# A change to a kernel

A Trainium2 kernel in raw Bass. Each change is traced through the code before it is run; then its result is given, and at the end why.

## The kernel

This version passes the check below. Parts that the changes do not touch are left out, as marked.

~~~python
from contextlib import ExitStack
import concourse.bass as bass
from concourse import mybir
F32 = mybir.dt.float32
F16 = mybir.dt.float16
BF16 = mybir.dt.bfloat16
U32 = mybir.dt.uint32
ALU = mybir.AluOpType
ACT = mybir.ActivationFunctionType
P = 128
QUAD = 32
LN_EPS = 1e-5
SUM_EPS = 1e-5
SLOPE = 0.01
def gnn_kernel(nc, x, adj, W_sa, a_sa, W_g, b_g, Wa, ba, Wb, bb, W1, b1, out):
    N, D = x.shape
    PAIRS = -(-N // (2 * P))
    TILES = 2 * PAIRS
    QN = TILES * QUAD
    HALVES = D // P
    LAST = PAIRS - 1
    RING = 8
    LAG = 6
    ONE, G0, T0, HIW = D, D + 2, 2 * D + 2, 2 * D + 4
    LOW = 2 * D + 2
    GROUPS = [(0, 2), (2, 4), (4, 8), (8, PAIRS)]
    BATCHES = [(0, 1), (1, 2), (2, 3), (3, 4), (4, 5), (5, 7), (7, 9), (9, PAIRS)]
    CHUNKS = [(0, 6), (6, PAIRS)]
    SPREAD = [(1, 7), (7, PAIRS)]
    NC = len(CHUNKS)
    ORDER = [LAST - 1, LAST] + list(range(LAST - 1))
    def chunk_of(u):
        return [c for c, (a, b) in enumerate(CHUNKS) if a <= u < b][0]
    def batch_of(i):
        return [n for n, (a, b) in enumerate(BATCHES) if a <= i < b][0]
    def group_of(i):
        return [g for g, (a, b) in enumerate(GROUPS) if a <= i < b][0]
    with ExitStack() as ctx:
        def sb(name, shape, dt=F32):
            return ctx.enter_context(nc.sbuf_tensor(name, shape, dt))
        def ps(name, banks=1):
            return ctx.enter_context(nc.psum_tensor(name, [P, banks * 512], F32))
        def sem(name):
            return ctx.enter_context(nc.semaphore(name))
        sl_store = nc.dram_tensor("sl_store", [PAIRS, 2 * P], F32, kind="Internal").ap()
        adjT_store = nc.dram_tensor("adjT_store", [PAIRS, P, PAIRS * 256], U32, kind="Internal").ap()
        xs = sb("xs", [P, TILES, D])
        HI = sb("HI", [P, TILES, HIW], F16)
        LO = sb("LO", [P, TILES, LOW], F16)
# ... lines 50 to 52 left out
        adjT = [sb(f"adjT{k}", [P, PAIRS, 2, P, 2], BF16) for k in range(2)]
        Z = sb("Z", [P, RING, 2, 2 * P])
        E2 = sb("E2", [P, RING, 2, 2 * P], BF16)
        srw = sb("srw", [P, TILES, 6])
        sr99 = sb("sr99", [P, TILES])
        sr01 = sb("sr01", [P, TILES])
        el = sb("el", [P, TILES])
        bst = sb("bst", [P, 2, 2, 6])
        mv = sb("mv", [P, PAIRS, 2, 2])
        ve = sb("ve", [P, PAIRS, 2])
        rstd = sb("rstd", [P, PAIRS, 2])
        nmr = sb("nmr", [P, PAIRS, 2])
        unused = sb("unused", [P, 1])
        halfs = sb("halfs", [P, PAIRS, 2])
        epss = sb("epss", [P, PAIRS, 2])
        hf = sb("hf", [P, 2, 2, D])
        hTx = sb("hTx", [P, 2, 2, HALVES, 2 * P], F16)
        hfx = sb("hfx", [P, 2, HALVES, 2, P], F16)
        ident = sb("ident", [P, P])
        w6 = sb("w6", [P, 6, HALVES])
        w6rest = sb("w6rest", [P, 6, HALVES])
        w6s = sb("w6s", [P, HALVES, 18], BF16)
        bias2 = sb("bias2", [P, 2])
        nbias = sb("nbias", [P, 2])
        wrows = sb("wrows", [8, P])
# ... lines 78 to 85 left out
        wh = sb("wh", [P, HALVES, 2 * D], F16)
        wl = sb("wl", [P, HALVES, 2 * D], F16)
# ... lines 88 to 107 left out
        hTh, hTl = hTx[:, :, 0], hTx[:, :, 1]
# ... lines 109 to 124 left out
        dn = accA[1]
        def bank(t, e):
            return t[:, 512 * e:512 * e + 512]
        x_in = [sem(f"x_in{g}") for g in range(len(GROUPS))]
# ... lines 129 to 135 left out
        w1_in = sem("w1_in")
        bias_in = sem("bias_in")
        rep_in = sem("rep_in")
        pads = sem("pads")
        padrow = sem("padrow")
        consts = sem("consts")
        id0 = sem("id0")
        wprep = sem("wprep")
        nbias_ok = sem("nbias_ok")
        bnr = sem("bnr")
        stats = sem("stats")
        vplus = sem("vplus")
        rstd_ok = sem("rstd_ok")
        nmr_ok = sem("nmr_ok")
        bnr1 = sem("bnr1")
        stats1 = sem("stats1")
        vplus1 = sem("vplus1")
        rstd1_ok = sem("rstd1_ok")
        nmr1_ok = sem("nmr1_ok")
        hf_ok = sem("hf_ok")
        hT_ps = sem("hT_ps")
        hTh_ok = sem("hTh_ok")
        hTl_ok = sem("hTl_ok")
        proj = sem("proj")
        srw_ok = sem("srw_ok")
        sr99_ok = sem("sr99_ok")
        diag_ok = sem("diag_ok")
# ... lines 163 to 165 left out
        sl_in = [sem(f"sl_in{g}") for g in range(len(SPREAD))]
        el_ok = sem("el_ok")
        dn_ps = sem("dn_ps")
        hi_ok = sem("hi_ok")
        lo_ok = sem("lo_ok")
        th_ok = sem("th_ok")
        tc_ok = sem("tc_ok")
        wabs_ok = sem("wabs_ok")
# ... lines 174 to 177 left out
        whi_ok = sem("whi_ok")
        wlo_ok = sem("wlo_ok")
# ... lines 180 to 238 left out
        def x_count(g):
            return 16 * (4 if g < len(GROUPS) - 1 else 6)
        def adj_count(m, c):
            return 16 * (4 * (m + 1) if m < LAST else 4 * LAST + 12)
        def out_count(k, b):
            return 16 * sum({LAST: 3, LAST - 2: 2}.get(ORDER[j], 1) for j in range(k + 1) if j % 2 == b)
        block = ctx.enter_context(nc.Block())
        @block.sync
        def _(sp):
# ... lines 248 to 257 left out
            def spread_left(g):
                a, b = SPREAD[g]
                sp.wait_ge(srw_ok, b)
                sp.dma_start(bass.AP(sl_store.tensor, 2 * P * a, [[1, P], [P, 2 * (b - a)]]), srw[:, 2 * a:2 * b, 3],
                             allow_slow_non_contiguous=True).then_inc(sl_out[g], 16)
                sp.wait_ge(sl_out[g], 16)
                sp.dma_start(slw[:, a:b], bass.AP(sl_store.tensor, 2 * P * a, [[0, P], [2 * P, b - a], [1, 2 * P]])
                             ).then_inc(sl_in[g], 16)
            def keep_adj(m):
                sp.wait_ge(tr_ok, NC * (m + 1))
                sp.dma_start(adjT_store[m], adjT[m % 2][:].rearrange("p u e i v -> p (u e i v)").bitcast(U32)
                             ).then_inc(stored[m % 2], 16)
# ... lines 270 to 275 left out
            def turn_rows1(m):
                sp.wait_ge(hf1l_ok, m + 1)
                if m >= 1:
                    sp.wait_ge(dn1_ps, m)
                sp.dma_start_transpose(hTx[:, 0].rearrange("p a h (e i) -> p (a h e) i", e=2),
                                       hfx[:].rearrange("p a h e d -> p (a h e d)")).then_inc(hT1_in, 16)
# ... lines 282 to 300 left out
        def _(pool):
            pool.memset(ident[:], 0.0).then_inc(id0, 1)
            pool.memset(ones[:], 1.0).then_inc(consts, 1)
            pool.memset(halfs[:], -0.5).then_inc(consts, 1)
            pool.memset(epss[:], LN_EPS).then_inc(consts, 1)
            pool.memset(HI[:, :, ONE:G0], 1.0).then_inc(consts, 1)
            pool.wait_ge(id0, 1)
            pool.affine_select(out=ident[:], in_=ident[:], compare_op=ALU.not_equal, fill=1.0, base=0,
                               pattern=[[-1, P]], channel_multiplier=1).then_inc(consts, 1)
            def load_adj(m, c):
                u0, u1 = CHUNKS[c]
# ... lines 312 to 316 left out
                for b in range(4):
                    w0, w1_ = 64 * u0, min(64 * u1, QN if b < 3 else QN - 1)
                    base = m * 64 * N + QN * b + w0
                    if m < LAST:
                        src = bass.AP(adj.tensor, base, [[2 * N, QUAD], [N, 2], [QN * N, 4], [1, w1_ - w0]])
                        pool.dma_start(stage[32 * b:32 * b + 32, :, :, w0:w1_], src).then_inc(adj_in[c], 16)
                        continue
                    for e, r0, r1, rows in ((0, 0, 4, QUAD), (1, 0, 3, QUAD), (1, 3, 4, QUAD - 1)):
                        src = bass.AP(adj.tensor, base + (e + r0 * QN) * N,
                                      [[2 * N, rows], [QN * N, r1 - r0], [1, w1_ - w0]])
                        pool.dma_start(stage[32 * b:32 * b + rows, e, r0:r1, w0:w1_], src).then_inc(adj_in[c], 16)
            def inv_stds(n):
                a, b = BATCHES[n]
                pool.wait_ge(stats, b)
                pool.tensor_tensor(ve[:, a:b], mv[:, a:b, :, 1], epss[:, 0:b - a], ALU.add).then_inc(vplus, 1)
                pool.wait_ge(vplus, n + 1)
                pool.tensor_tensor(rstd[:, a:b], ve[:, a:b], halfs[:, 0:b - a], ALU.pow).then_inc(rstd_ok, 1)
            def score_parts(i):
                pool.wait_ge(srw_ok, i + 1)
                tiles = slice(2 * i, 2 * i + 2)
                pool.tensor_scalar(sr99[:, tiles], srw[:, tiles, 0], 1.0 - SLOPE, None, ALU.mult).then_inc(sr99_ok, 1)
                pool.tensor_scalar(sr01[:, tiles], srw[:, tiles, 0], -SLOPE, None, ALU.mult).then_inc(sr99_ok, 1)
            def gate_columns(i):
                pool.wait_ge(srw_ok, i + 1)
                pool.wait_ge(winv_ok, 2)
                tiles = slice(2 * i, 2 * i + 2)
                if i >= 1:
                    pool.wait_ge(tc_ok, i)
                pool.tensor_scalar(tcol[:], srw[:, tiles, 4:6], winv[:, 2:3], None, ALU.mult).then_inc(tcol_ok, 1)
                pool.wait_ge(tcol_ok, i + 1)
                pool.tensor_copy(HI[:, tiles, T0:HIW], tcol[:]).then_inc(th_ok, 1)
                pool.wait_ge(th_ok, i + 1)
                pool.tensor_tensor(LO[:, tiles, 2 * D:LOW], tcol[:], HI[:, tiles, T0:HIW],
                                   ALU.subtract).then_inc(tc_ok, 1)
            def score_weight_parts():
                pool.wait_ge(wprep, 2 * HALVES)
                pool.wait_ge(w6_ok, 2)
                part = [w6s[:, :, 6 * j:6 * j + 6].rearrange("p h k -> p k h") for j in range(3)]
                pool.tensor_copy(part[0], w6[:]).then_inc(w6s_ok, 1)
                pool.wait_ge(w6s_ok, 1)
                pool.tensor_tensor(w6rest[:], w6[:], part[0], ALU.subtract).then_inc(w6r_ok, 1)
                pool.wait_ge(w6r_ok, 1)
                pool.tensor_copy(part[1], w6rest[:]).then_inc(w6s_ok, 1)
                pool.wait_ge(w6s_ok, 2)
                pool.tensor_tensor(part[2], w6rest[:], part[1], ALU.subtract).then_inc(w6s_ok, 1)
            pool.wait_ge(consts, 5)
            inv_stds(0)
            inv_stds(1)
# ... lines 365 to 369 left out
            pool.wait_ge(bias_in, 32)
            pool.tensor_scalar(nbias[:], bias2[:], -1.0, None, ALU.mult).then_inc(nbias_ok, 1)
            loads = {6: (1, 0), 7: (1, 1), 11: (2, 0), 12: (2, 1)}
            for s in range(PAIRS):
# ... lines 374 to 381 left out
            def with_bias(m):
                pool.wait_ge(gate_ok, m + 1)
                if m == 0:
                    pool.wait_ge(rep_in, 32)
                else:
                    pool.wait_ge(wx_ok, m)
                for e in range(2):
                    ins = pool.tensor_scalar(wm[:, e], bgrep[:], gate[:, e, 1:2], None, ALU.mult)
                ins.then_inc(bgb_ok, 1)
                pool.wait_ge(bgb_ok, m + 1)
                pool.wait_ge(ub_ok, 2 * m + 2)
                pool.tensor_tensor(wm[:], wm[:], ub[:], ALU.add).then_inc(bg_ok, 1)
            def residual(m):
                pool.wait_ge(wx_ok, m + 1)
                pool.tensor_scalar(wx[:], wx[:], 0.5, 0.5, ALU.mult, ALU.add).then_inc(half_ok, 1)
                pool.wait_ge(half_ok, m + 1)
                tiles = slice(2 * m, 2 * m + 2)
                pool.tensor_tensor(xs[:, tiles], xs[:, tiles], wx[:], ALU.add).then_inc(x1_ok, 1)
            def inv_std1(m):
                pool.wait_ge(stats1, m + 1)
                pool.tensor_tensor(ve[:, m], mv[:, m, :, 1], epss[:, 0], ALU.add).then_inc(vplus1, 1)
                pool.wait_ge(vplus1, m + 1)
                pool.tensor_tensor(rstd[:, m], ve[:, m], halfs[:, 0], ALU.pow).then_inc(rstd1_ok, 1)
            load_adj(3, 0)
            with_bias(0)
# ... lines 407 to 436 left out
        def _(act):
# ... lines 438 to 441 left out
            act.dma_start(arep, bass.AP(a_sa.tensor, 0, [[0, P], [1, 2 * D]])).then_inc(arep_in, 16)
            act.wait_ge(consts, 5)
            act.activation(unused[:], halfs[:, 0, 0:1], ACT.Exp)
            def norm(i):
                act.wait_ge(x_in[group_of(i)], x_count(group_of(i)))
                act.wait_ge(nmr_ok, batch_of(i) + 1)
                if i >= 2:
                    act.wait_ge(hT_ps, i - 1)
                for e in range(2):
                    act.activation(hf[:, i % 2, e], xs[:, 2 * i + e], ACT.Relu, bias=nmr[:, i, e:e + 1],
                                   scale=rstd[:, i, e:e + 1]).then_inc(hf_ok, 1)
            def turned(i):
                act.wait_ge(hT_ps, i + 1)
                if 2 <= i <= 3:
                    act.wait_ge(proj, i - 1)
                if i >= 2:
                    act.wait_ge(dn_ps, 2 * i - 2)
                act.activation(hTh[:, i % 2].rearrange("p h n -> p (h n)"), tp[:], ACT.Copy).then_inc(hTh_ok, 1)
            def first_weights(k):
                act.wait_ge(winv_ok, 1 if k < 2 else 2)
                src = wsg[k] if k < 2 else w1
                dst = wh[:, :, k * D:(k + 1) * D] if k < 2 else w1h[:]
                act.activation(dst, src, ACT.Copy, scale=winv[:, (0, 1, 3)[k]:(0, 1, 3)[k] + 1]).then_inc(whi_ok, 1)
            def first_half(i, e):
                src = dn[:].rearrange("p (e k d) -> p e k d", e=2, k=2)
                act.wait_ge(dn_ps, 2 * i + e + 1)
                dst = bass.AP(HI[:].tensor, (2 * i + e) * HIW, [[TILES * HIW, P], [G0, 2], [1, D]])
                act.activation(dst, src[:, e], ACT.Copy).then_inc(hi_ok, 1)
            def left_first():
                act.wait_ge(wide, 1)
                act.activation(slw[:, 0], bank(accE, 1)[:, 0:2 * P], ACT.Copy).then_inc(left_ok, 1)
            def leaky(m, u):
                n = m * PAIRS + u
                if n == 0:
                    act.wait_ge(left_ok, 1)
                if u == 0 and m in [a for a, _ in SPREAD]:
                    act.wait_ge(sl_in[[a for a, _ in SPREAD].index(m)], 16)
                if m == 0:
                    act.wait_ge(sr99_ok, 2 * u + 2)
                if n >= RING:
                    act.wait_ge(unit_done, n - RING + 1)
                for v in range(2):
                    t = 2 * u + v
                    ins = act.activation(Z[:, n % RING, v], slw[:, m], ACT.Relu, bias=sr99[:, t:t + 1],
                                         scale=1.0 - SLOPE)
                ins.then_inc(pl_ok, 1)
            def expo(m, u):
                n = m * PAIRS + u
                act.wait_ge(pl_ok, n + 1)
                for v in range(2):
                    t = 2 * u + v
                    ins = act.activation(Z[:, n % RING, v], Z[:, n % RING, v], ACT.Exp, bias=sr01[:, t:t + 1],
                                         scale=-1.0)
                ins.then_inc(exp_ok, 1)
            def gate_exp(m):
                act.wait_ge(zg_ok, m + 1)
                if m == 0:
                    act.wait_ge(nbias_ok, 1)
                for k in range(2):
                    ins = act.activation(eg[:, :, k], zg[:, :, k], ACT.Exp, bias=nbias[:, k:k + 1], scale=-1.0)
                ins.then_inc(eg_ok, 1)
            def gated_b(m):
                act.wait_ge(gscale_ok, m + 1)
                if m >= 1:
                    act.wait_ge(bg_ok, m)
                act.activation(degs[:, 2 * m:2 * m + 2], accA[m % 2][:].rearrange("p (e n) -> p e n", e=2)[:, :, 0],
                               ACT.Copy)
                for e in range(2):
                    act.activation(ub[:, e], bank(accA[m % 2], e)[:, 2:D + 2], ACT.Copy,
                                   scale=gscale[:, e, 1:2]).then_inc(ub_ok, 1)
            def half_tanh(m):
                act.wait_ge(wm_ok, 2 * m + 2)
                if m >= 1:
                    act.wait_ge(x1_ok, m)
                act.activation(wx[:], wm[:], ACT.Tanh, scale=0.5).then_inc(wx_ok, 1)
            def norm1(m):
                act.wait_ge(x1_ok, m + 1)
                act.wait_ge(nmr1_ok, m + 1)
                act.wait_ge(hf1l_ok, m) if m else act.wait_ge(hT_ps, PAIRS)
                for e in range(2):
                    act.activation(hf[:, 0, e], xs[:, 2 * m + e], ACT.Relu, bias=nmr[:, m, e:e + 1],
                                   scale=rstd[:, m, e:e + 1]).then_inc(hf1_ok, 1)
            def rounded1(m):
                act.wait_ge(hf1_ok, 2 * m + 2)
                if m >= 1:
                    act.wait_ge(hT1_in, 16 * m)
                act.activation(hfx[:, 0].rearrange("p h e d -> p e h d"),
                               hf[:, 0].rearrange("p e (h d) -> p e h d", h=HALVES), ACT.Copy).then_inc(hf1h_ok, 1)
            def first_halves1(m):
                act.wait_ge(dn1_ps, m + 1)
                act.activation(HI1[:, 2 * m:2 * m + 2, :], pw[:].rearrange("p (e d) -> p e d", e=2),
                               ACT.Copy).then_inc(hi1_ok, 1)
# ... lines 534 to 538 left out
            for s in range(PAIRS + 7):
                if s == 0:
                    first_half(0, 0)
                if s + 1 < PAIRS:
                    turned(s + 1)
                if s == 0:
                    first_half(0, 1)
                if s + 2 < PAIRS:
                    norm(s + 2)
                if 0 <= s - 6 < PAIRS:
                    expo(0, s - 6)
                if 0 < s < PAIRS:
                    first_half(s, 0)
                    first_half(s, 1)
                if s == 2:
                    left_first()
                if 0 <= s - 5 < PAIRS:
                    leaky(0, s - 5)
                if s == 11:
                    first_weights(2)
            for m in range(1, PAIRS):
                for u in range(PAIRS + 1):
                    if u == 1 and m >= 2:
                        norm1(m - 2)
                    if u == 2 and m >= 2:
                        rounded1(m - 2)
                    if u == 6 and m >= 3:
                        first_halves1(m - 3)
                    if u == 7:
                        half_tanh(m - 1)
                    if m == 1 and u == 1:
                        act.wait_ge(srw_ok, PAIRS)
                        act.activation(el[:], srw[:, :, 3], ACT.Exp, scale=SLOPE).then_inc(el_ok, 1)
                    if m == 1 and u == 3:
                        gate_exp(0)
                    if m == 1 and u == 5:
                        gated_b(0)
                    if u == (10 if m == 1 else 9):
                        gate_exp(m)
                    if u == 12:
                        gated_b(m)
                    if u < PAIRS:
                        leaky(m, u)
                    if u >= 1:
                        expo(m, u - 1)
            norm1(LAST - 1)
            rounded1(LAST - 1)
            first_halves1(LAST - 2)
            half_tanh(LAST)
            first_halves1(LAST - 1)
# ... lines 589 to 615 left out
        def _(pe):
            def transposes(dst, src):
                for h in range(HALVES):
                    for e in range(2):
                        ins = pe.transpose(dst[:, (2 * h + e) * P:(2 * h + e + 1) * P],
                                           src[:, e, h * P:(h + 1) * P], ident[:])
                return ins
            def turn(i):
                pe.wait_ge(hf_ok, 2 * i + 2)
                if i >= 1:
                    pe.wait_ge(hTl_ok, i)
                transposes(tp, hf[:, i % 2]).then_inc(hT_ps, 1)
            def keep_busy(n):
                for _ in range(n):
                    pe.matmul(accA[0][:, 0:2 * P], ones[:].bitcast(BF16)[:, 0:P], ones[:].bitcast(BF16), start=True,
                              stop=True)
            def turn_weights():
                pe.wait_ge(wrows_in, 32)
                pe.transpose(pw[:, 0:8], wrows[:], ident[0:8, 0:8]).then_inc(wturn, 1)
            def project(i):
                if i == 0:
                    pe.wait_ge(w6s_ok, 3)
                pe.wait_ge(hTl_ok, i + 1)
                if i >= 1:
                    pe.wait_ge(srw_ok, i)
                for e in range(2):
                    for h in range(HALVES):
                        rows = slice(e * P, (e + 1) * P)
                        pe.matmul(pw[:, 18 * e:18 * e + 18], hTh[:, i % 2, h, rows], w6s[:, h], start=(h == 0),
                                  stop=False)
                        ins = pe.matmul(pw[:, 18 * e:18 * e + 12], hTl[:, i % 2, h, rows], w6s[:, h, 0:12],
                                        start=False, stop=(h == HALVES - 1))
                ins.then_inc(proj, 1)
            def widen_first():
                pe.wait_ge(diag_ok, 1)
                pe.matmul(bank(accE, 1)[:, 0:2 * P], ones[:], diag[:].rearrange("p e n -> p (e n)"), start=True,
                          stop=True).then_inc(wide, 1)
            def dense(i):
                if i == 0:
                    pe.wait_ge(wlo_ok, 2)
                pe.wait_ge(hTl_ok, i + 1)
                for e in range(2):
                    if i <= 1 and e == 1:
                        turn(i + 1)
                    if i == 1 and e == 1:
                        project(0)
                    if i >= 1:
                        pe.wait_ge(lo_ok, 2 * i - 1 + e)
                    rows = slice(e * P, (e + 1) * P)
                    for h in range(HALVES):
                        pe.matmul(bank(dn, e), hTh[:, i % 2, h, rows], wh[:, h], start=(h == 0), stop=False)
                        pe.matmul(bank(dn, e), hTh[:, i % 2, h, rows], wl[:, h], start=False, stop=False)
                        ins = pe.matmul(bank(dn, e), hTl[:, i % 2, h, rows], wh[:, h], start=False,
                                        stop=(h == HALVES - 1))
                    ins.then_inc(dn_ps, 1)
            def spread_weights(k0, k1, n):
                pe.wait_ge(wdiag_ok, n)
                pe.matmul(accE[:, 0:(k1 - k0) * P], ones16, wdiag[:, k0:k1].rearrange("p k n -> p (k n)"),
                          start=True, stop=True).then_inc(wspread, 1)
            def neighbours(m, u):
                if u in [a for a, _ in CHUNKS]:
                    pe.wait_ge(tr_ok, NC * m + chunk_of(u) + 1)
                if u == 0 and m >= 2:
                    pe.wait_ge(ub_ok, 2 * (m - 1))
                if u == 0 and m == 1:
                    pe.wait_ge(lo_ok, 2 * PAIRS)
                if m == 0:
                    pe.wait_ge(lo_ok, 2 * u + 2)
                    pe.wait_ge(tc_ok, u + 1)
                for v in range(2):
                    t = 2 * u + v
                    for e in range(2):
                        w = adjT[m % 2][:, u, e, :, v]
                        dst = bank(accA[m % 2], e)
                        pe.matmul(dst[:, 0:D + 4], w, HI[:, t, ONE:HIW], start=(t == 0), stop=False)
                        ins = pe.matmul(dst[:, 2:D + 4], w, LO[:, t, D:LOW], start=False, stop=(t == TILES - 1))
                if u == LAST:
                    ins.then_inc(a_done, 1)
            def unit(m, u):
# ... lines 695 to 701 left out
                if m == 0:
                    pe.wait_ge(lo_ok, 2 * u + 2)
                for v in range(2):
                    t = 2 * u + v
# ... lines 706 to 715 left out
            def dense1(m):
                if m == 0:
                    pe.wait_ge(wlo_ok, 3)
                    pe.wait_ge(srw_ok, PAIRS)
                else:
                    pe.wait_ge(lo1_ok, m)
# ... lines 722 to 730 left out
            SETS = [accA[1], accA[0], accE]
# ... lines 732 to 755 left out
            def pooled_tile(k, e):
                if e == 0:
                    pe.wait_ge(y_ok, 2 * (k - 2))
                for u in range(PAIRS):
                    if e == 0 and u in [a for a, _ in CHUNKS]:
                        pe.wait_ge(adj_ld[chunk_of(u)][k % 3], 16 * ((k - 2) // 3 + 1))
                    for v in range(2):
                        t = 2 * u + v
                        w = adj1[k % 3][:, u, e, :, v]
                        dst = bank(SETS[k % 3], e)[:, 0:D]
                        pe.matmul(dst, w, HI1[:, t, :], start=(t == 0), stop=False)
                        ins = pe.matmul(dst, w, LO1[:, t, :], start=False, stop=(t == TILES - 1))
                ins.then_inc(tile_done, 1)
            pe.wait_ge(consts, 5)
            keep_busy(16)
            turn_weights()
            keep_busy(8)
            spread_weights(0, 2, 1)
            turn(0)
            keep_busy(20)
            for s in range(PAIRS):
                dense(s)
                if s == 0:
                    keep_busy(5)
                if s == 1:
                    spread_weights(2, 4, 2)
                    turn(3)
                    project(1)
                if s == 2:
                    project(2)
                    widen_first()
                if 2 <= s and s + 2 < PAIRS:
                    turn(s + 2)
                if 1 <= s < 4:
                    keep_busy(4)
                if s >= 6:
                    neighbours(0, s - 6)
                if s >= 7:
                    unit(0, s - 7)
                if s >= 2 and s + 1 < PAIRS:
                    project(s + 1)
            for u in range(PAIRS - 6, PAIRS):
                neighbours(0, u)
# ... lines 799 to 841 left out
        def _(dve):
            dve.memset(stage[96:P, :, :, QN - 1:QN], 0.0).then_inc(pads, 1)
            dve.memset(xs[96:P, TILES - 1, :], 0.0).then_inc(pads, 1)
            def row_stats(i):
                dve.wait_ge(x_in[group_of(i)], x_count(group_of(i)))
                if i >= 2:
                    dve.wait_ge(stats, i - 1)
                for e in range(2):
                    ins = dve.bn_stats(bst[:, i % 2, e], xs[:, 2 * i + e])
                ins.then_inc(bnr, 1)
                dve.wait_ge(bnr, i + 1)
                for e in range(2):
                    ins = dve.bn_aggr(mv[:, i, e], bst[:, i % 2, e])
                ins.then_inc(stats, 1)
            def minus_mean(n):
                a, b = BATCHES[n]
                dve.wait_ge(rstd_ok, n + 1)
                dve.scalar_tensor_tensor(out=nmr[:, a:b], in0=mv[:, a:b, :, 0], scalar=-1.0, in1=rstd[:, a:b],
                                         op0=ALU.mult, op1=ALU.mult).then_inc(nmr_ok, 1)
            def score_weights():
                dve.wait_ge(wsg_in, 32)
                dve.wait_ge(arep_in, 16)
                for h in range(HALVES):
                    for k, dst in enumerate((w6[:, 3, h:h + 1], w6[:, 0, h:h + 1])):
                        dve.tensor_tensor_reduce(out=prod[2 * h + k], in0=wsg[0][:, h, :],
                                                 in1=arep[:, k * D:(k + 1) * D], scale=1.0, scalar=0.0, op0=ALU.mult,
                                                 op1=ALU.add, accum_out=dst).then_inc(wprep, 1)
            def largest(k0, k1):
                for k in range(k0, k1):
                    src = [wsg[0].rearrange("p h d -> p (h d)"), wsg[1].rearrange("p h d -> p (h d)"),
                           w6[:, 4:6, :].rearrange("p k h -> p (k h)"), w1.rearrange("p h d -> p (h d)")][k]
                    dve.tensor_reduce(out=wabs[:, k:k + 1], in_=src, axis=mybir.AxisListType.X, op=ALU.max,
                                      apply_absolute_value=True).then_inc(wabs_ok, 1)
            def on_diagonal(k0, k1):
                dve.wait_ge(wabs_ok, k1)
                for k in range(k0, k1):
                    ins = dve.tensor_scalar(wdiag[:, k], ident[:], wabs[:, k:k + 1], None, ALU.mult)
                ins.then_inc(wdiag_ok, 1)
            def scales(k0, k1, done):
                dve.wait_ge(wspread, done)
                dve.tensor_reduce(out=wmax0[:, k0:k1],
                                  in_=accE[:, 0:(k1 - k0) * P].rearrange("p (k n) -> p k n", k=k1 - k0),
                                  axis=mybir.AxisListType.X, op=ALU.max).then_inc(wmax_c, 1)
                dve.wait_ge(wmax_c, 2 * done - 1)
                dve.tensor_scalar(wmax[:, k0:k1], wmax0[:, k0:k1], 1e-30, None, ALU.max).then_inc(wmax_c, 1)
                dve.wait_ge(wmax_c, 2 * done)
                dve.reciprocal(winv[:, k0:k1], wmax[:, k0:k1]).then_inc(winv_ok, 1)
            def second_weights(k):
                dve.wait_ge(whi_ok, k + 1)
                dve.wait_ge(winv_ok, 1 if k < 2 else 2)
                src = wsg[k] if k < 2 else w1
                hi = wh[:, :, k * D:(k + 1) * D] if k < 2 else w1h[:]
                lo = wl[:, :, k * D:(k + 1) * D] if k < 2 else w1l[:]
                col = (0, 1, 3)[k]
                dve.scalar_tensor_tensor(out=lo, in0=src, scalar=winv[:, col:col + 1], in1=hi, op0=ALU.mult,
                                         op1=ALU.subtract).then_inc(wlo_ok, 1)
            def turned_second(i):
                dve.wait_ge(hTh_ok, i + 1)
                dve.tensor_tensor(hTl[:, i % 2].rearrange("p h n -> p (h n)"), tp[:],
                                  hTh[:, i % 2].rearrange("p h n -> p (h n)"), ALU.subtract).then_inc(hTl_ok, 1)
            def take_scores(i):
                dve.wait_ge(proj, i + 1)
                dve.tensor_reduce(out=srw[:, 2 * i:2 * i + 2, :],
                                  in_=pw[:, 0:36].rearrange("p (e j k) -> p e k j", e=2, j=3),
                                  axis=mybir.AxisListType.X, op=ALU.add).then_inc(srw_ok, 1)
            def diagonal_first():
                dve.wait_ge(srw_ok, 1)
                for e in range(2):
                    ins = dve.tensor_scalar(diag[:, e], ident[:], srw[:, e, 3:4], None, ALU.mult)
                ins.then_inc(diag_ok, 1)
            def second_half(i, e):
                dve.wait_ge(hi_ok, 2 * i + e + 1)
                first = bass.AP(HI[:].tensor, (2 * i + e) * HIW, [[TILES * HIW, P], [G0, 2], [1, D]])
                dve.tensor_tensor(LO[:, 2 * i + e, 0:2 * D].rearrange("p (k d) -> p k d", k=2),
                                  bank(dn, e).rearrange("p (k d) -> p k d", k=2), first,
                                  ALU.subtract).then_inc(lo_ok, 1)
            def turn_adj(m, c):
                u0, u1 = CHUNKS[c]
                dve.wait_ge(adj_in[c], adj_count(m, c))
                if m >= 2:
                    if m == 2:
                        dve.wait_ge(unit_done, u1)
                    else:
                        dve.wait_ge(a_done, m - 1)
                    dve.wait_ge(mask_ok, (m - 2) * PAIRS + u1)
                    dve.wait_ge(stored[m % 2], 16 * (m // 2))
                for e in range(2):
                    src = stage[:, e].bitcast(U32).rearrange("p b (u r) -> p b u r", r=QUAD)[:, :, u0:u1]
                    dst = adjT[m % 2][:, u0:u1, e].rearrange("p u (b c) v -> p b u (c v)", b=4).bitcast(U32)
                    ins = dve.transpose(dst, src)
                ins.then_inc(tr_ok, 1)
            def mask(m, u):
                n = m * PAIRS + u
                dve.wait_ge(exp_ok, n + 1)
                dve.wait_ge(tr_ok, NC * m + chunk_of(u) + 1)
                rows = adjT[m % 2][:, u].rearrange("p e i v -> p v (e i)")
                dve.tensor_tensor(Z[:, n % RING], rows, Z[:, n % RING], ALU.mult).then_inc(mask_ok, 1)
            def split(m, u):
                n = m * PAIRS + u
                dve.wait_ge(mask_ok, n + 1)
                hi = Z[:, n % RING].bitcast(BF16).rearrange("p v (i w) -> p v i w", w=2)[:, :, :, 1]
                dve.tensor_tensor(E2[:, n % RING], Z[:, n % RING], hi, ALU.subtract).then_inc(e2_ok, 1)
            def gate_args(m):
                dve.wait_ge(a_done, m + 1)
                for e in range(2):
                    ins = dve.scalar_tensor_tensor(out=zg[:, e], in0=bank(accA[m % 2], e)[:, D + 2:D + 4],
                                                   scalar=wmax[:, 2:3], in1=srw[:, 2 * m + e, 1:3], op0=ALU.mult,
                                                   op1=ALU.add)
                ins.then_inc(zg_ok, 1)
            def gates(m):
                dve.wait_ge(eg_ok, m + 1)
                dve.tensor_scalar(eg1[:], eg[:], 1.0, None, ALU.add).then_inc(gate_c, 1)
                dve.wait_ge(gate_c, m + 1)
                if m >= 1:
                    dve.wait_ge(ub_ok, 2 * m)
                    dve.wait_ge(bg_ok, m)
                dve.reciprocal(gate[:], eg1[:]).then_inc(gate_ok, 1)
                dve.wait_ge(gate_ok, m + 1)
                dve.tensor_tensor(gscale[:], gate[:], bass.AP(wmax[:].tensor, 0, [[4, P], [0, 2], [1, 2]]),
                                  ALU.mult).then_inc(gscale_ok, 1)
            def row_sums(m):
                if m == 0:
                    dve.wait_ge(el_ok, 1)
                dve.wait_ge(unit_done, (m + 1) * PAIRS)
                for e in range(2):
                    ins = dve.scalar_tensor_tensor(out=ssum[:, e:e + 1], in0=el[:, 2 * m + e:2 * m + e + 1],
                                                   scalar=SUM_EPS, in1=bank(accE, e)[:, D:D + 1], op0=ALU.mult,
                                                   op1=ALU.add)
                ins.then_inc(rs_c, 1)
                dve.wait_ge(rs_c, m + 1)
                dve.reciprocal(rs[:], ssum[:]).then_inc(rs_ok, 1)
                dve.wait_ge(rs_ok, m + 1)
                dve.tensor_tensor(rsg[:], rs[:], gscale[:, :, 0], ALU.mult).then_inc(rsg_ok, 1)
                dve.wait_ge(rsg_ok, m + 1)
                dve.wait_ge(bg_ok, m + 1)
                for e in range(2):
                    dve.scalar_tensor_tensor(out=wm[:, e], in0=bank(accE, e)[:, 0:D], scalar=rsg[:, e:e + 1],
                                             in1=wm[:, e], op0=ALU.mult, op1=ALU.add).then_inc(wm_ok, 1)
            def row_stats1(m):
                dve.wait_ge(x1_ok, m + 1)
                for e in range(2):
                    ins = dve.bn_stats(bst[:, 0, e], xs[:, 2 * m + e])
                ins.then_inc(bnr1, 1)
                dve.wait_ge(bnr1, m + 1)
                for e in range(2):
                    ins = dve.bn_aggr(mv[:, m, e], bst[:, 0, e])
                ins.then_inc(stats1, 1)
            def minus_mean1(m):
                dve.wait_ge(rstd1_ok, m + 1)
                dve.scalar_tensor_tensor(out=nmr[:, m], in0=mv[:, m, :, 0], scalar=-1.0, in1=rstd[:, m],
                                         op0=ALU.mult, op1=ALU.mult).then_inc(nmr1_ok, 1)
            def rounded_second1(m):
                dve.wait_ge(hf1h_ok, m + 1)
                dve.tensor_tensor(hfx[:, 1].rearrange("p h e d -> p e h d"),
                                  hf[:, 0].rearrange("p e (h d) -> p e h d", h=HALVES),
                                  hfx[:, 0].rearrange("p h e d -> p e h d"), ALU.subtract).then_inc(hf1l_ok, 1)
            def second_halves1(m):
                dve.wait_ge(hi1_ok, m + 1)
                dve.tensor_tensor(LO1[:, 2 * m:2 * m + 2, :], pw[:].rearrange("p (e d) -> p e d", e=2),
                                  HI1[:, 2 * m:2 * m + 2, :], ALU.subtract).then_inc(lo1_ok, 1)
            def gate_weights():
                dve.wait_ge(wturn, 1)
                rows = pw[:, 0:8].rearrange("p (k r) -> p k r", k=2)
                dve.tensor_copy(w6[:, 4:6, :], rows[:, :, 0:2]).then_inc(w6_ok, 1)
                dve.tensor_copy(w6[:, 1:3, :], rows[:, :, 2:4]).then_inc(w6_ok, 1)
                dve.wait_ge(w6_ok, 2)
            row_stats(0)
            row_stats(1)
            dve.wait_ge(wsg_in, 32)
            largest(0, 1)
            minus_mean(0)
            largest(1, 2)
            on_diagonal(0, 2)
            minus_mean(1)
            gate_weights()
            largest(2, 3)
            scales(0, 2, 1)
            second_weights(0)
            turned_second(0)
            second_weights(1)
            score_weights()
            row_stats(2)
            second_half(0, 0)
            minus_mean(2)
            turned_second(1)
            second_half(0, 1)
            dve.wait_ge(w1_in, 16)
            largest(3, 4)
            on_diagonal(2, 4)
            row_stats(3)
            take_scores(0)
            row_stats(4)
            minus_mean(3)
            scales(2, 4, 2)
            diagonal_first()
            turns = {5: (0, 0), 6: (0, 1), 10: (1, 0), 11: (1, 1)}
            for s in range(1, PAIRS + 6):
                if 2 < s < PAIRS:
                    take_scores(s)
                if s + 1 < PAIRS:
                    turned_second(s + 1)
                if s == 2:
                    minus_mean(5)
                if s < PAIRS:
                    second_half(s, 0)
                    second_half(s, 1)
                if s <= 2:
                    take_scores(s)
                if s in (1, 3, 5):
                    minus_mean({1: 4, 3: 6, 5: 7}[s])
                for j in (2 * s + 3, 2 * s + 4):
                    if j < PAIRS:
                        row_stats(j)
                if s == 12:
                    second_weights(2)
                if s in turns:
                    turn_adj(*turns[s])
                if 0 <= s - 6 < PAIRS:
                    mask(0, s - 6)
                    split(0, s - 6)
            for m in range(1, PAIRS):
                for u in range(PAIRS):
                    if m == 1 and u == 1:
                        gate_args(0)
                    if m == 1 and u == 2:
                        turn_adj(2, 0)
                    if m == 1 and u == 3:
                        gates(0)
                    if u == (6 if m == 1 else 4):
                        row_sums(m - 1)
                    if m == 1 and u == 7:
                        turn_adj(2, 1)
                    if u == 5 and m >= 2:
                        rounded_second1(m - 2)
                    if u == (8 if m == 1 else 6):
                        gate_args(m)
                    if u == 7 and m >= 3:
                        second_halves1(m - 3)
                    if u == 8 and m + 2 < PAIRS:
                        turn_adj(m + 2, 0)
                    if u == (11 if m == 1 else 9):
                        gates(m)
                    if u == 10:
                        row_stats1(m - 1)
                    if u == 12:
                        minus_mean1(m - 1)
                    mask(m, u)
                    split(m, u)
                if m + 2 < PAIRS:
                    turn_adj(m + 2, 1)
            row_sums(LAST)
            rounded_second1(LAST - 1)
            second_halves1(LAST - 2)
# ... lines 1095 to 1099 left out
            def degrees():
                dve.wait_ge(ub_ok, 2 * PAIRS)
                dve.tensor_scalar(degm[:], degs[:], 1.0, None, ALU.max).then_inc(degm_ok, 1)
                dve.wait_ge(degm_ok, 1)
                dve.reciprocal(drp[:], degm[:]).then_inc(drp_ok, 1)
                dve.wait_ge(drp_ok, 1)
                dve.tensor_scalar(drw[:], drp[:], wmax[:, 3:4], None, ALU.mult).then_inc(drw_ok, 1)
                dve.tensor_scalar(selfw[:], drp[:], 1.0, wmax[:, 3:4], ALU.add, ALU.mult).then_inc(selfw_ok, 1)
                dve.wait_ge(drw_ok, 1)
            def pooled_out(k, e):
                t = 2 * ORDER[k] + e
                dve.scalar_tensor_tensor(out=[wx, wm][k % 2][:, e], in0=bank([accA[1], accA[0], accE][k % 3], e)[:, 0:D],
                                         scalar=drw[:, t:t + 1], in1=hpw[:, e], op0=ALU.mult,
                                         op1=ALU.add).then_inc(y_ok, 1)
# ... lines 1114 to 1126 left out
            def output_tile(k, e):
                dve.wait_ge(tile_done, e + 1)
                dve.wait_ge(hpw_ok, k + 1)
                dve.wait_ge(o_ok, k - 1)
                pooled_out(k, e)
                dve.wait_ge(y_ok, 2 * k + 1 + e)
                dve.wait_ge(o_out[k % 2], out_count(k - 2, k % 2))
                dve.scalar_tensor_tensor(out=osb[k % 2][:, e], in0=[wx, wm][k % 2][:, e], scalar=0.0,
                                         in1=xs[:, 2 * ORDER[k] + e],
                                         op0=ALU.max, op1=ALU.add).then_inc(o_ok, 1)
# ... lines 1137 to 1141 left out
_INS = ['x', 'adj', 'L0_gnn_W_sa', 'L0_gnn_a_sa', 'L0_gnn_W_gcnb', 'L0_gnn_b_gcnb', 'L0_gnn_Wa', 'L0_gnn_ba',
        'L0_gnn_Wb', 'L0_gnn_bb', 'L1_gnn_W', 'L1_gnn_b']
def kernel(**inputs):
# ... lines 1145 to 1150 left out
    for name in _INS:
        a = _np.ascontiguousarray(inputs[name])
        arrays[f"in_{name}_dram"] = a
        args.append(nc.dram_tensor(f"in_{name}_dram", a.shape, _mybir.dt.from_np(a.dtype), kind="ExternalInput").ap())
    shape = inputs['x'].shape
    args.append(nc.dram_tensor("out_0_dram", shape, _mybir.dt.float32, kind="ExternalOutput").ap())
# ... lines 1157 to 1160 left out
~~~

## The check

Each version is built for the chip and then run in the instruction-level simulator with its race detector on. The run must end, and the outputs must be finite and agree with the reference within bounds. A version can fail by a data race, a semaphore race, a deadlock, NaN or inf, wrong values, a read of memory that it has not written, or a refusal by the build. The simulator fills memory that was never written with NaN and refuses most reads of bytes that still belong to an earlier tile.

## Change 1, to the kernel above

~~~diff
--- before.py
+++ after.py
@@ -62,6 +62,7 @@
         ve = sb("ve", [P, PAIRS, 2])
         rstd = sb("rstd", [P, PAIRS, 2])
         nmr = sb("nmr", [P, PAIRS, 2])
+        nmean = sb("nmean", [P, PAIRS, 2])
         unused = sb("unused", [P, 1])
         halfs = sb("halfs", [P, PAIRS, 2])
         epss = sb("epss", [P, PAIRS, 2])
@@ -145,6 +146,7 @@
         bnr = sem("bnr")
         stats = sem("stats")
         vplus = sem("vplus")
+        nmean_ok = sem("nmean_ok")
         rstd_ok = sem("rstd_ok")
         nmr_ok = sem("nmr_ok")
         bnr1 = sem("bnr1")
@@ -329,8 +331,12 @@
                 a, b = BATCHES[n]
                 pool.wait_ge(stats, b)
                 pool.tensor_tensor(ve[:, a:b], mv[:, a:b, :, 1], epss[:, 0:b - a], ALU.add).then_inc(vplus, 1)
+                pool.tensor_scalar(nmean[:, a:b], mv[:, a:b, :, 0], -1.0, None, ALU.mult).then_inc(nmean_ok, 1)
                 pool.wait_ge(vplus, n + 1)
                 pool.tensor_tensor(rstd[:, a:b], ve[:, a:b], halfs[:, 0:b - a], ALU.pow).then_inc(rstd_ok, 1)
+                pool.wait_ge(nmean_ok, n + 1)
+                pool.wait_ge(rstd_ok, n + 1)
+                pool.tensor_tensor(nmr[:, a:b], nmean[:, a:b], rstd[:, a:b], ALU.mult).then_inc(nmr_ok, 1)
             def score_parts(i):
                 pool.wait_ge(srw_ok, i + 1)
                 tiles = slice(2 * i, 2 * i + 2)
@@ -550,12 +556,16 @@
                 if 0 < s < PAIRS:
                     first_half(s, 0)
                     first_half(s, 1)
-                if s == 2:
+                if s == 3:
                     left_first()
                 if 0 <= s - 5 < PAIRS:
                     leaky(0, s - 5)
                 if s == 11:
                     first_weights(2)
+            act.wait_ge(srw_ok, PAIRS)
+            act.activation(el[:], srw[:, :, 3], ACT.Exp, scale=SLOPE).then_inc(el_ok, 1)
+            gate_exp(0)
+            gated_b(0)
             for m in range(1, PAIRS):
                 for u in range(PAIRS + 1):
                     if u == 1 and m >= 2:
@@ -566,14 +576,7 @@
                         first_halves1(m - 3)
                     if u == 7:
                         half_tanh(m - 1)
-                    if m == 1 and u == 1:
-                        act.wait_ge(srw_ok, PAIRS)
-                        act.activation(el[:], srw[:, :, 3], ACT.Exp, scale=SLOPE).then_inc(el_ok, 1)
-                    if m == 1 and u == 3:
-                        gate_exp(0)
-                    if m == 1 and u == 5:
-                        gated_b(0)
-                    if u == (10 if m == 1 else 9):
+                    if u == 9:
                         gate_exp(m)
                     if u == 12:
                         gated_b(m)
@@ -651,21 +654,37 @@
                 pe.matmul(bank(accE, 1)[:, 0:2 * P], ones[:], diag[:].rearrange("p e n -> p (e n)"), start=True,
                           stop=True).then_inc(wide, 1)
             def dense(i):
-                if i == 0:
-                    pe.wait_ge(wlo_ok, 2)
                 pe.wait_ge(hTl_ok, i + 1)
                 for e in range(2):
-                    if i <= 1 and e == 1:
-                        turn(i + 1)
                     if i == 1 and e == 1:
+                        turn(2)
                         project(0)
-                    if i >= 1:
-                        pe.wait_ge(lo_ok, 2 * i - 1 + e)
+                    pe.wait_ge(lo_ok, 2 * i - 1 + e)
                     rows = slice(e * P, (e + 1) * P)
                     for h in range(HALVES):
                         pe.matmul(bank(dn, e), hTh[:, i % 2, h, rows], wh[:, h], start=(h == 0), stop=False)
                         pe.matmul(bank(dn, e), hTh[:, i % 2, h, rows], wl[:, h], start=False, stop=False)
                         ins = pe.matmul(bank(dn, e), hTl[:, i % 2, h, rows], wh[:, h], start=False,
+                                        stop=(h == HALVES - 1))
+                    ins.then_inc(dn_ps, 1)
+            def dense_first():
+                rows = [slice(e * P, (e + 1) * P) for e in range(2)]
+                pe.wait_ge(hTh_ok, 1)
+                for k in range(2):
+                    pe.wait_ge(whi_ok, k + 1)
+                    for e in range(2):
+                        for h in range(HALVES):
+                            pe.matmul(bank(dn, e)[:, k * D:(k + 1) * D], hTh[:, 0, h, rows[e]],
+                                      wh[:, h, k * D:(k + 1) * D], start=(k == 0 and h == 0), stop=False)
+                pe.wait_ge(hTl_ok, 1)
+                for e in range(2):
+                    for h in range(HALVES):
+                        pe.matmul(bank(dn, e), hTl[:, 0, h, rows[e]], wh[:, h], start=False, stop=False)
+                turn(1)
+                pe.wait_ge(wlo_ok, 2)
+                for e in range(2):
+                    for h in range(HALVES):
+                        ins = pe.matmul(bank(dn, e), hTh[:, 0, h, rows[e]], wl[:, h], start=False,
                                         stop=(h == HALVES - 1))
                     ins.then_inc(dn_ps, 1)
             def spread_weights(k0, k1, n):
@@ -774,15 +793,16 @@
             turn(0)
             keep_busy(20)
             for s in range(PAIRS):
-                dense(s)
+                dense(s) if s else dense_first()
                 if s == 0:
                     keep_busy(5)
                 if s == 1:
-                    spread_weights(2, 4, 2)
                     turn(3)
                     project(1)
                 if s == 2:
+                    spread_weights(2, 4, 2)
                     project(2)
+                if s == 3:
                     widen_first()
                 if 2 <= s and s + 2 < PAIRS:
                     turn(s + 2)
@@ -853,11 +873,6 @@
                 for e in range(2):
                     ins = dve.bn_aggr(mv[:, i, e], bst[:, i % 2, e])
                 ins.then_inc(stats, 1)
-            def minus_mean(n):
-                a, b = BATCHES[n]
-                dve.wait_ge(rstd_ok, n + 1)
-                dve.scalar_tensor_tensor(out=nmr[:, a:b], in0=mv[:, a:b, :, 0], scalar=-1.0, in1=rstd[:, a:b],
-                                         op0=ALU.mult, op1=ALU.mult).then_inc(nmr_ok, 1)
             def score_weights():
                 dve.wait_ge(wsg_in, 32)
                 dve.wait_ge(arep_in, 16)
@@ -873,6 +888,7 @@
                     dve.tensor_reduce(out=wabs[:, k:k + 1], in_=src, axis=mybir.AxisListType.X, op=ALU.max,
                                       apply_absolute_value=True).then_inc(wabs_ok, 1)
             def on_diagonal(k0, k1):
+                dve.wait_ge(consts, 5)
                 dve.wait_ge(wabs_ok, k1)
                 for k in range(k0, k1):
                     ins = dve.tensor_scalar(wdiag[:, k], ident[:], wabs[:, k:k + 1], None, ALU.mult)
@@ -1009,10 +1025,8 @@
             row_stats(1)
             dve.wait_ge(wsg_in, 32)
             largest(0, 1)
-            minus_mean(0)
             largest(1, 2)
             on_diagonal(0, 2)
-            minus_mean(1)
             gate_weights()
             largest(2, 3)
             scales(0, 2, 1)
@@ -1022,34 +1036,33 @@
             score_weights()
             row_stats(2)
             second_half(0, 0)
-            minus_mean(2)
             turned_second(1)
             second_half(0, 1)
+            row_stats(3)
+            take_scores(0)
+            turned_second(2)
+            second_half(1, 0)
+            second_half(1, 1)
             dve.wait_ge(w1_in, 16)
             largest(3, 4)
             on_diagonal(2, 4)
-            row_stats(3)
-            take_scores(0)
+            take_scores(1)
             row_stats(4)
-            minus_mean(3)
-            scales(2, 4, 2)
-            diagonal_first()
+            row_stats(5)
             turns = {5: (0, 0), 6: (0, 1), 10: (1, 0), 11: (1, 1)}
-            for s in range(1, PAIRS + 6):
+            for s in range(2, PAIRS + 6):
                 if 2 < s < PAIRS:
                     take_scores(s)
                 if s + 1 < PAIRS:
                     turned_second(s + 1)
-                if s == 2:
-                    minus_mean(5)
                 if s < PAIRS:
                     second_half(s, 0)
                     second_half(s, 1)
-                if s <= 2:
-                    take_scores(s)
-                if s in (1, 3, 5):
-                    minus_mean({1: 4, 3: 6, 5: 7}[s])
-                for j in (2 * s + 3, 2 * s + 4):
+                if s == 2:
+                    take_scores(2)
+                    scales(2, 4, 2)
+                    diagonal_first()
+                for j in (2 * s + 2, 2 * s + 3):
                     if j < PAIRS:
                         row_stats(j)
                 if s == 12:
@@ -1059,27 +1072,24 @@
                 if 0 <= s - 6 < PAIRS:
                     mask(0, s - 6)
                     split(0, s - 6)
+            gate_args(0)
+            gates(0)
+            turn_adj(2, 0)
             for m in range(1, PAIRS):
                 for u in range(PAIRS):
-                    if m == 1 and u == 1:
-                        gate_args(0)
-                    if m == 1 and u == 2:
-                        turn_adj(2, 0)
-                    if m == 1 and u == 3:
-                        gates(0)
-                    if u == (6 if m == 1 else 4):
+                    if u == 4:
                         row_sums(m - 1)
-                    if m == 1 and u == 7:
+                    if m == 1 and u == 6:
                         turn_adj(2, 1)
                     if u == 5 and m >= 2:
                         rounded_second1(m - 2)
-                    if u == (8 if m == 1 else 6):
+                    if u == 6:
                         gate_args(m)
                     if u == 7 and m >= 3:
                         second_halves1(m - 3)
                     if u == 8 and m + 2 < PAIRS:
                         turn_adj(m + 2, 0)
-                    if u == (11 if m == 1 else 9):
+                    if u == 9:
                         gates(m)
                     if u == 10:
                         row_stats1(m - 1)
~~~

### Trace

1. Hunks in order.
 - New SBUF tensor `nmean` [P, PAIRS, 2] and semaphore `nmean_ok`.
 - Pool `inv_stds`: adds the `nmean` product, two waits, and the `nmr` product with `nmr_ok`.
 - Act: `left_first` moves from s 2 to s 3. `el`, `gate_exp(0)` and `gated_b(0)` move ahead of the m loop. `gate_exp(1)` moves from u 10 to 9.
 - PE: `dense(0)` becomes `dense_first` (banks of `dn` = `accA[1]`, `turn(1)`). `spread_weights(2,4,2)` moves to s 2 (`accE` bank 0), `widen_first` to s 3 (bank 1).
 - DVE: `minus_mean` is removed and `on_diagonal` gains `wait_ge(consts, 5)`. The prologue is reordered and takes trip 1, so the loop starts at 2. `row_stats` indices shift to 2s+2 and 2s+3.
 - DVE: `gate_args(0)`, `gates(0)` and `turn_adj(2,0)` go before m=1. `row_sums(0)` moves 6→4, `turn_adj(2,1)` 7→6, `gate_args(1)` 8→6, `gates(1)` 11→9.

2. Sizes. `minus_mean1` at u == 12 and the 13-entry schedule suggest PAIRS = 13, TILES = 26. A `dn` bank holds 2D columns, so D = 256. `nmean` takes 13*2*4 = 104 bytes per partition, which is small growth.

3. Does the `nmean`/`nmr` path have writers before readers? Pool waits `stats >= b`, reads `mv`, writes `nmean` slots a:b, then waits `nmean_ok >= n+1` and `rstd_ok >= n+1` before the product. The product reads what the two earlier Pool instructions wrote, so these waits matter, and both are present. All operands are fp32 SBUF, legal for Pool. Act's `norm` still waits `nmr_ok >= batch_of(i)+1`, with one increment per batch from one engine. The later `minus_mean1` write to `nmr[:, m]` follows `rstd1_ok`, which follows `x1_ok`, far behind Act's `norm(m)` reads.

4. Which waits left with `minus_mean`? Each held DVE for `rstd_ok`, and `rstd_ok >= 1` also implied that Pool had finished `ident`. `on_diagonal(0,2)` reads `ident[:]`. The added `dve.wait_ge(consts, 5)` covers the affine_select increment. `diagonal_first` reads `ident` later on the same queue. DVE reads neither `halfs` nor `epss`.

5. `dense_first` accumulation bits. For bank e, the first matmul is k=0, h=0 over columns 0:256 with start=True. The Trainium skill says this clears bits over the whole 2 KiB bank in the written quadrants. k=0, h=1 adds. k=1, h=0 writes columns 256:512 with start=False: bits are clear, so it overwrites. k=1, h=1 adds. The four later 512-column matmuls per bank add everywhere. The start for bank 1 touches only bank 1. `keep_busy` uses `accA[0]`. The products equal the old sum in another order.

6. `dense_first` operands. `hTh_ok >= 1` covers `hTh[:, 0]`; `whi_ok >= 1`, then 2, covers the halves of `wh`; `hTl_ok >= 1` precedes `hTl`; `wlo_ok >= 2` precedes `wl`. DVE issues `second_weights(0)`, `turned_second(0)`, `second_weights(1)` with no wait on `dn_ps`. `turn(1)` waits `hf_ok >= 4` and `hTl_ok >= 1`, so both readers of `tp` have finished. `norm(1)` needs `nmr_ok` 2, from `inv_stds(1)`, printed just after `inv_stds(0)` and needing `stats` 2. Act lines 534 to 538 are left out, but neither first-weight helper waits on dense output.

7. PE trip 1. `dense(1)`, e=0 waits `lo_ok >= 1`; e=1 runs `turn(2)` (`hf_ok` 6, `hTl_ok` 2), then `project(0)` (`w6s_ok` 3), then waits `lo_ok` 2. DVE gives `second_half(0,0)`, `turned_second(1)`, `second_half(0,1)`, `row_stats(3)`, `take_scores(0)`. `turned(2)` waits `hT_ps` 3, `proj` 1, `dn_ps` 2, all supplied. Act then needs `norm(3)`, hence `nmr_ok` 4 and `stats` 4, and `row_stats(3)` is already issued. Then `first_half(1,*)` serves DVE's `second_half(1,*)`. PE's `turn(3)` needs `hf_ok` 8 and `hTl_ok` 3, and `project(1)` needs `srw_ok` 1. `take_scores(1)` follows. No cycle in this trip.

8. Can Pool reach `inv_stds(3)` in time? Lines 365 to 369 and 374 to 381 are left out. In the old order DVE passed `minus_mean(3)` before `scales(2,4,2)`, so `inv_stds(3)` cannot sit behind `winv_ok >= 2`. It could have sat behind `srw_ok` 1 or `stats` 4, both now given before `second_half(1,0)`. If something needed `stats` 5 it would be `inv_stds(4)`, which comes later in `nmr_ok` order.

9. Trip 2, `scales(2,4,2)` now late. DVE does `turned_second(3)`, `second_half(2,*)`, `take_scores(2)`, then `scales`. `first_half(2,0)` follows `norm(4)` on Act, which needs `nmr_ok` 5, so `inv_stds(4)` with `stats` 5, and `row_stats(4)` is issued earlier. The question is whether Pool meets `gate_columns(0)`, which waits `winv_ok >= 2`, before `inv_stds(4)`. That would close a cycle. The old `minus_mean(4)` came after `scales`, so the old order does not exclude it. The deciding Pool lines are left out, so this remains open and no fault is established.

10. The rest of trip 2. PE `spread_weights(2,4,2)` needs `wdiag_ok` 2, from `on_diagonal(2,4)` in the prologue. It overwrites `accE` bank 0 after `scales(0,2,1)` read it, ordered by that same later DVE increment. `project(2)` needs `srw_ok` 2, met by `take_scores(1)`. `turn(4)` follows `project(2)`, so `turned(4)` cannot overwrite `hTh[:, 0]` early. `scales` finds `wspread` 2.

11. `widen_first` at s 3 waits `diag_ok`, issued at DVE trip 2. `left_first` on Act at s 3 waits `wide`. `leaky(0,0)` at s 5 waits `left_ok`. `unit(0,0)` starts at PE s 7, behind the scores.

12. Coverage of moved calls. `row_stats`: 0 to 5 before the loop, then 6,7 / 8,9 / 10,11 / 12 at s 2 to 5. `inv_stds(5)` needs 7, for `norm(5)` at Act s 3: supplied by s 2. `inv_stds(7)` needs 13, for `norm(9)` at s 7: supplied by s 5. `turned_second`, `second_half` and `take_scores` each run 0 to 12 once, in order.

13. The turn from m=0 to m=1. After its last `mask`/`split`, DVE waits `a_done` 1, and PE's `neighbours(0,12)` needs only `lo_ok` 26, `tc_ok` 13 and `tr_ok` 2. Act completes `expo(0,12)` at s 18 of 0..19, then `el` and `gate_exp(0)`, which gets `zg_ok` 1. `gates(0)` gets `eg_ok` 1, and `gated_b(0)` gets `gscale_ok` 1. `turn_adj(2,0)` waits `unit_done` 6 and `mask_ok` 6, fed by finished splits; readers of `adjT[0]` chunk 0 are finished, since `a_done` 1 was met. Pool prints `load_adj(3,0)` before `with_bias(0)`; the earlier turn can only help it.

14. m=1 body. `row_sums(0)` at u 4 waits `el_ok`, `unit_done` 13 and `bg_ok` 1; the m=0 units depend on nothing from m=1. Act's `half_tanh(0)` at u 7 gets `wm_ok` 2. `turn_adj(2,1)` at u 6 waits `unit_done` 13. `gate_args(1)` at u 6 waits `a_done` 2. Is `neighbours(1,12)` behind `unit(1,6)`? PE lines 799 to 841 are left out, though the same position 6 is used for every m >= 2. Act's `gate_exp(1)` at u 9 precedes `expo(1,8)` but needs only `zg_ok` 2, issued at DVE u 6. `gates(1)` at u 9 then finds `eg_ok` 2, `ub_ok` 2 and `bg_ok` 1. `turn_adj(3,0)` at u 8 needs `mask_ok` 19, and 21 masks have been issued by then.

15. Weighing. No printed line shows a race, a wrong value or a missing writer. The riskiest new access is the split start in `dense_first`, closed by the bank-wide clear of step 5; the `ident` read is closed by `wait_ge(consts, 5)`. The remaining danger is a deadlock through unseen Pool order (step 9) or PE order (step 14). The forecast is a pass.

Verdict before the run: it passes the check (chance of passing: 77 in 100).

### Result

The version passed the check.

## Why change 1 passed

A near version failed with a data race:

~~~text
RaceCondition: Single-core race (core 0)
READ(ident) without proper synchronization with prior op WRITE(ident) which is Pool instruction #11, but this READ is only synchronized with Pool instructions through #4.
Prior Instruction I-198 :  PL TensorScalarAffineSelect out=[dt.float32@ident_set:[[128, 128], [1, 128]]] in=[R[Pool_val_1065353216_199], dt.float32@ident_set:[[128, 128], [1, 128]]] base=0 pattern=[[-1, 128]] channel_multiplier=1 compare_op=AluOpType.not_equal fill_value=nan  update:S[consts]++1
[cut]
~~~

From that version to this one:

~~~diff
--- before.py
+++ after.py
@@ -889,4 +889,5 @@
                                       apply_absolute_value=True).then_inc(wabs_ok, 1)
             def on_diagonal(k0, k1):
+                dve.wait_ge(consts, 5)
                 dve.wait_ge(wabs_ok, k1)
                 for k in range(k0, k1):
~~~

The easiest break is the read of `ident[:]` in `on_diagonal(0, 2)`. Pool writes `ident` twice, and the last write is the `affine_select`, which increments `consts`. In the passing kernel before the change, `minus_mean(0)` stood ahead of it on DVE and waited `rstd_ok`. Pool reaches that increment only after its own `pool.wait_ge(consts, 5)`, so the wait covered `ident` indirectly. The change moves the product to Pool and deletes `minus_mean`, and that cover goes with it. The waits left before the read (`x_in`, `bnr`, `wsg_in`, `wabs_ok`) do not count the `affine_select`. `dve.wait_ge(consts, 5)` restores the order: five Pool instructions each add 1, so 5 requires the `affine_select` too.

The near version differs only by that line. Its message names `ident`, the `affine_select` as Pool instruction #11, and a reader synchronized only through #4. It does not name the reader; `on_diagonal(0, 2)` is likely. The rule, an ordering wait between one engine's write and another's read, comes from the message, and the Trainium skill's overview page also calls unsynced concurrent access a hazard. Two other new risks hold by printed lines: the waits on `nmean_ok` and `rstd_ok` before the Pool product, and the single start per bank in `dense_first`. How a chip would behave is not run.

The trace in hindsight. The forecast was right. Step 4 decided it: it saw that the wait removed with `minus_mean` had covered `ident`, and named the added line. Step 13 is false in "readers of adjT[0] chunk 0 are finished, since a_done 1 was met": `a_done` counts the PE reads, not the sync queue's read in `keep_adj(0)`. The DVE masks are covered by `mask_ok`, and the sync queue's read in `keep_adj(0)` by `dve.wait_ge(stored[m % 2], 16 * (m // 2))`, which is 16 for m = 2. Step 2's PAIRS = 13 is a guess, since N is not printed and no 13-entry schedule is either. Steps 8, 9, 13 and 14 rested partly on left-out Pool, PE or `unit` lines; the pass settles the deadlock doubts of steps 9 and 14 for the simulator.

To carry over. When a helper is removed from one engine and its work moved to another, list every buffer that its wait had covered indirectly, constants built once at the start included, and find a wait that still covers it, directly or indirectly, before each remaining cross-engine read.
